# A change to a kernel

A Trainium2 kernel in raw Bass. Each change is traced through the code before it is run; then its result is given, and at the end why.

## The inputs

From the reference program:

~~~python
kernel_name = 'mk_xattn_ffn_d2_seqx_r8_2553f0'
~~~

The reference program's inputs, by name, type and shape:

~~~text
x: float32 [16, 64, 256]
ctx_512: float32 [16, 64, 64]
L0_ffn_router_w: float32 [8, 256]
L0_ffn_gate_w: float32 [8, 512, 256]
L0_ffn_up_w: float32 [8, 512, 256]
L0_ffn_down_w: float32 [8, 256, 512]
L1_xattn_Wq: float32 [2048, 256]
L1_xattn_w_kc_q: float32 [16, 128, 192]
L1_xattn_w_kc_kv: float32 [16, 128, 64]
L1_xattn_W_qr: float32 [16, 192, 64]
L1_xattn_W_kr: float32 [16, 64, 64]
L1_xattn_Wo: float32 [256, 2048]
L1_ffn_weight: float32 [256, 256]
L1_ffn_scale: float32 [256]
L1_ffn_expert_masks: float32 [32, 256, 256]
L1_ffn_router_w: float32 [32, 256]
~~~

## The kernel

This version passes the check below. Parts that the changes do not touch are left out, as marked.

~~~python
from contextlib import ExitStack
import numpy as np
import concourse.bass as bass
from concourse import mybir
F32, F32R, BF16, I16, I32, U32 = mybir.dt.float32, mybir.dt.float32r, mybir.dt.bfloat16, mybir.dt.int16, mybir.dt.int32, mybir.dt.uint32
ALU, ACT, AX = mybir.AluOpType, mybir.ActivationFunctionType, mybir.AxisListType
P = 128
NT = 8
H = 256
S = 64
NPAIR = 16
NKV = 8
# ... lines 13 to 24 left out
NE_D = 32
PACK = 8
B_BITS = 3
NPAIR_D = NE_D + NT - 1
# ... lines 29 to 40 left out
MASKS_EACH = 4
UNITS = [(0, 0), (0, 1), (2, 0), (2, 1), (1, 0), (1, 1)]
SBUF_BASE, SBUF_END = 16512, 229344
C_IOTA, C_ROW, C_TILE, C_KCOS, C_KSIN, C_QCOS = 0, 128, 129, 137, 201, 265
C_W = C_QCOS + 3 * 2 * S
# ... lines 46 to 76 left out
def build(nc, x, ctx_in, cst_in, sel_in, kv_in, router_w, ffn_w, fold_in,
          weight_t, scale, masks_t, router_dt, out):
    with ExitStack() as ctx:
        places = {}
        place = [SBUF_BASE]
        def sb(name, shape, dt=F32):
            n = int(np.prod(shape[1:])) * (2 if dt == BF16 else 4)
            at = place[0]
            place[0] = (at + n + 31) // 32 * 32
            places[name] = at
            return nc.alloc_sbuf_tensor_at(name, shape, dt, offset=at)
# ... lines 88 to 91 left out
        bank = [ctx.enter_context(nc.psum_tensor(f"bank{i}", [P, 512], F32)) for i in range(8)]
# ... lines 93 to 95 left out
        cst = sb("cst", [P, C_W])
# ... lines 97 to 104 left out
        ones = sb("ones", [P, P])
        ones_b = sb("ones_b", [P, P], BF16)
        before = sb("before", [P, P], BF16)
# ... lines 108 to 187 left out
        WE = sb("WE", [P, NE_D, 2 * H])
# ... lines 189 to 191 left out
        for u in range(NU):
            place[0] = places["WE"] + MASKS_EACH * FOLD_SLOT[u] * 4 * 2 * H
            end = place[0] + MASKS_EACH * 4 * 2 * H
            AW_hi.append(sb(f"AW_hi{u}", [P, 2, 2 * QD], F32R))
            AW_lo.append(sb(f"AW_lo{u}", [P, 2, 2 * QD], F32R))
            AW_full.append(over(f"AW_full{u}", f"AW_lo{u}", [P, 2, 2 * QD], F32))
            MW.append(sb(f"MW{u}", [P, 2, 2 * P]))
            assert place[0] <= end
        assert places["AW_hi1"] >= y_end
        folds = []
        for i, at in enumerate((b_place, places["xq32"], c_last + 4 * (F_W + R_W), c_last + 8 * (F_W + R_W), c_last,
                                b_place + 4 * (F_W + R_W), kvr_place)):
            place[0] = at
            folds.append(sb(f"fold{i}", [P, F_W + R_W]))
        assert places["fold3"] + 4 * (F_W + R_W) <= SBUF_END and places["fold1"] + 4 * (F_W + R_W) <= places["xg0"]
        assert places["fold6"] + 4 * (F_W + R_W) <= places["kvr2"]
        folds.append(folds[0])
        f_rot = [f[:, F_W:F_W + R_W] for f in folds]
        def fold_part(u, lo, n):
            return folds[u][:, lo:lo + 2 * n].rearrange("p (h n) -> p h n", h=2)
        f_wq, f_kcq, f_wo, f_kv = ([fold_part(u, lo, n) for u in range(NU)] for lo, n in ((0, H), (2 * H, QD), (2 * H + 2 * QD, H), (4 * H + 2 * QD, S)))
        place[0] = b_place
        roped = [sb(f"roped{i}", [P, 2, 512]) for i in range(4)]
        assert place[0] <= places["VW"]
        place[0] = kvr_place
        roped += [sb(f"roped{i}", [P, 2, 512]) for i in range(4, NUNIT)]
        assert place[0] <= places["kvr2"]
        place[0] = c_last
        w_raw = sb("w_raw", [P, 2, H])
        wT = sb("wT", [P, 2 * H])
        o_scale = sb("o_scale", [P, H])
        rdT = sb("rdT", [P, 2, NE_D])
        rd_c = sb("rd_c", [P, 2, NE_D])
        xT = [sb(f"xT{i}", [P, 2 * P]) for i in range(2)]
        pT_d = [sb(f"pT_d{i}", [P, 2 * P]) for i in range(2)]
        assert place[0] <= SBUF_END - 2 * 4 * NT * H
        place[0] = b_place
        pay = sb("pay", [P, NT, PAY])
        assert place[0] <= places["VW"]
        place[0] = places["VW"]
        dg = sb("dg", [P, NT, PAY])
        assert place[0] <= places["XNT_hi"]
        place[0] = places["XNT_hi"]
        acc = sb("acc", [P, NT, H])
        assert place[0] <= places["qrT"]
        place[0] = places["XN"]
        l_d = sb("l_d", [P, NT, NE_D])
# ... lines 239 to 247 stand in the diff
        slot_block = sb("slot_block", [P, NT], U32)
        first_e = sb("first_e", [P, NT])
        turns_at = sb("turns_at", [P, NT])
        row_id = sb("row_id", [P, NT])
        row_e = sb("row_e", [P, NT])
        pair_b = sb("pair_b", [P, 8 * NGROUP])
        packed = sb("packed", [P, 8 * NGROUP // PACK])
        pair_bi = sb("pair_bi", [P, 8 * NGROUP // PACK], U32)
        s_row = sb("s_row", [P, NT])
        s_rest = sb("s_rest", [P, 2, NT])
        s_parts = sb("s_parts", [P, 3, NT], BF16)
        s_sorted = sb("s_sorted", [P, NT])
        owner_d = sb("owner_d", [P, NT], U32)
        final_at = sb("final_at", [P, NT - 1], U32)
        less_top = sb("less_top", [P, NT])
        minus_half = sb("minus_half", [P, NT])
        l_sum = sb("l_sum", [P, NT])
        top_w = sb("top_w", [P, NT])
        l_exp = sb("l_exp", [P, NT, NE_D])
        assert place[0] <= places["XNT"]
        place[0] = places["qrT"]
        at_row_d = sb("at_row_d", [P, NT, P], BF16)
        of_block_d = sb("of_block_d", [P, 3, NT, NT], BF16)
        of_scale_d = sb("of_scale_d", [P, NT, 3, NT], BF16)
        at_pair = sb("at_pair", [P, 8 * NGROUP, NT - 1])
        row_w = sb("row_w", [P, NT, NE_D])
        assert place[0] <= places["probT"]
        place[0] = places["XNT"]
        dgT = sb("dgT", [P, NT, 2 * P])
        pT_d += xT
        assert place[0] <= SBUF_END
        x_tok = nc.dram_tensor("x_tok", (NT * P, PAY), F32).ap()
        x_rows = nc.dram_tensor("x_rows", (NT * P, XROW // 2), U32).ap()
        y_rows = nc.dram_tensor("y_rows", ((2 * NT + NBLK) * P, H), F32).ap()
        ctx_loaded, cst_loaded, out_stored = sem("ctx_loaded"), sem("cst_loaded"), sem("out_stored")
        rows_in = [sem(f"rows_in{i}") for i in range(NT // 2)]
        sel_loaded = sem("sel_loaded")
        consts_built, bconsts_built = sem("consts_built"), sem("bconsts_built")
        a_cleared, qn_ready, q_turned, qT_ready = sem("a_cleared"), sem("qn_ready"), sem("q_turned"), sem("qT_ready")
        nat_ready, nat_read = sem("nat_ready"), sem("nat_read")
        mx_ready, mx_turned, mxT_ready = sem("mx_ready"), sem("mx_turned"), sem("mxT_ready")
        scores_ready, probs_ready = sem("scores_ready"), sem("probs_ready")
        probs_turned, turned_read, table_loaded = sem("probs_turned"), sem("turned_read"), sem("table_loaded")
        pv_ready, pv_read, o_turned = sem("pv_ready"), sem("pv_read"), sem("o_turned")
# ... lines 292 to 325 left out
        pairs_ready, one_hots_ready, one_hots_summed, owner_d_ready = (
            sem(n) for n in ("pairs_ready", "one_hots_ready", "one_hots_summed", "owner_d_ready"))
# ... lines 328 to 331 left out
        dg_turned, dgT_ready, pT_ready, z_ready, z_added = (sem(n) for n in ("dg_turned", "dgT_ready", "pT_ready", "z_ready", "z_added"))
# ... lines 333 to 337 left out
        def inverse_root(dve, link, lo=0, hi=NT):
# ... lines 339 to 345 left out
        def positions(dve, link, R, start):
# ... lines 347 to 352 left out
            link(dve.tensor_scalar(blk, blk, MAGIC, MAGIC, ALU.add, ALU.subtract))
            link(dve.scalar_tensor_tensor(lo, blk, -float(P), pos, ALU.mult, ALU.add))
            link(dve.tensor_tensor(R.of_block[:, 0], blk[:, :, None].to_broadcast([P, n, R.n_blk]),
                                   cst[:, None, C_IOTA:C_IOTA + R.n_blk].to_broadcast([P, n, R.n_blk]), ALU.is_equal))
            for k in range(R.choices):
                c = slice(k * NT, (k + 1) * NT)
                dve.tensor_tensor(R.of_block[:, 1, c], R.of_block[:, 0, c],
                                  cst[:, C_TILE:C_TILE + NT, None].to_broadcast([P, NT, R.n_blk]), ALU.mult)
            dve.tensor_scalar(R.of_block[:, 2], R.of_block[:, 0], cst[:, C_ROW:C_ROW + 1], None, ALU.mult)
            for k in range(R.choices):
                c = slice(k * NT, (k + 1) * NT)
                dve.tensor_tensor(R.at_row[:, c], lo[:, c, None].to_broadcast([P, NT, P]),
                                  cst[:, None, C_IOTA:C_IOTA + P].to_broadcast([P, NT, P]), ALU.is_equal).then_inc(spots_ready, 1)
# ... lines 366 to 373 left out
        def count(pe, hot_of, n_e, B, done):
            hot = hot_of[:].rearrange("p t e -> p (t e)")
            n = NT * n_e
            for back in range(NT):
                pe.matmul(B[:, back * n_e:n], (ones_b if back else before)[:], hot[:, 0:n - back * n_e],
                          start=back == 0, stop=back == NT - 1, skip_group_check=True)
            for t in range(NT):
                mm = pe.matmul(B[:, n:n + n_e], ones_b[:], hot[:, t * n_e:(t + 1) * n_e],
                               start=t == 0, stop=t == NT - 1, skip_group_check=True)
# ... lines 383 to 396 left out
        def best(dve, link, R):
# ... lines 398 to 400 left out
            for t in range(NT):
                ins = dve.max_index(R.top_i[:, t, :], R.top[:, t, :], R.logits[:, t, :])
            link(ins)
        def mark(dve, link, R):
            link(dve.tensor_copy(R.top_f[:], R.top_i[:, :, 0:R.choices]))
            for k in range(R.choices):
                link(dve.tensor_tensor(R.hot[:, k], R.top_f[:, :, k:k + 1].to_broadcast([P, NT, R.n_e]),
                                       cst[:, None, C_IOTA:C_IOTA + R.n_e].to_broadcast([P, NT, R.n_e]), ALU.is_equal))
        @block.sync
        def _(sp):
# ... lines 411 to 426 left out
            sp.dma_start(cst[:], cst_in).then_inc(cst_loaded, 16)
# ... lines 428 to 467 left out
        def _(pool):
# ... lines 469 to 472 left out
            pool.memset(ones[:], 1.0).then_inc(consts_built, 1)
# ... lines 474 to 476 left out
            pool.memset(ones_b[:], 1.0).then_inc(bconsts_built, 1)
# ... lines 478 to 482 left out
            for dst, src in ((kvr2[:], ctx2), (kvr[:, :, 0, :], ctxn)):
                n = src.shape[1]
                r = rot[:, 0:n, :]
                cos = cst[:, None, C_KCOS:C_KCOS + S].to_broadcast([P, n, S])
                sin = cst[:, None, C_KSIN:C_KSIN + S].to_broadcast([P, n, S])
# ... lines 488 to 492 left out
            link(pool.tensor_scalar(spare[:], cst[:, C_IOTA:C_IOTA + NBLK], float(P), float(2 * NT * P), ALU.mult, ALU.add))
# ... lines 494 to 546 left out
        def _(pe):
# ... lines 548 to 561 left out
            def natural(t):
# ... lines 563 to 566 left out
                for kvhalf in range(2):
                    for bb in range(2):
                        for kvl in range(4):
                            mm = pe.matmul(bank[kvl][64 * bb:64 * bb + 64, kvhalf * 4 * S:(kvhalf + 1) * 4 * S],
                                           qT[t % 2][32 * kvl:32 * kvl + 32, kvhalf, bb * S:(bb + 1) * S],
                                           keys(t, kvl, bb, kvhalf), start=kvhalf == 0, stop=False, skip_group_check=True)
# ... lines 573 to 579 left out
            def total(e):
                pe.wait_ge(w_summed, e + 1)
                pe.wait_ge(mxT_ready, e + 1)
                pe.matmul(bank[7][:, 3 * P:3 * P + 3], ones[:], w_sum[e % 2][:], start=True, stop=True).then_inc(w_total, 1)
            def less_max(t):
                pe.wait_ge(mxT_ready, t + 1)
                pe.wait_ge(nat_read, 4 * t + 4)
                for kvl in range(4):
                    pe.matmul(bank[kvl][:], mxT[t % 2][:], negsel[:, kvl, :], start=False, stop=True,
                              skip_group_check=True).then_inc(scores_ready, 1)
# ... lines 590 to 814 left out
            def to_keys_outer(u, g):
# ... lines 816 to 819 left out
                for r in range(2):
                    for h, n, at in ((0, g, 0), (1, 2 + g, 192)):
                        pe.matmul(bank[2 + g][half(h, g) * S:(half(h, g) + 1) * S, :], MW[u][:, r, at:at + S], roped[n][:, r, :],
                                  start=r == 0, stop=False, skip_group_check=True)
            def to_keys_middle(u):
                pe.wait_ge(roped_ready, NUNIT * u + NUNIT + 2)
                pe.sem_inc(pe_waited, 1)
                for r in range(2):
                    for g in range(2):
                        for h in range(2):
                            at, to = h * S, half(h, g) * S
                            mm = pe.matmul(bank[2 + g][to:to + S, :], MW[u][at:at + S, r, S + at:2 * S + at], roped[4 + g][at:at + S, r, :],
                                           start=False, stop=r == 1, skip_group_check=True)
# ... lines 833 to 844 left out
                                       start=True, stop=True)
                mm.then_inc(s_ready, 1)
            def turn_probs(u):
                pe.wait_ge(prob_ready, 2 * u + 2)
                for t in range(NT):
                    if t % 4 == 0:
                        pe.wait_ge(ctxT_ready, 2 * u + t // 4 + 1)
                    mm = pe.transpose(bank[6 + t // 4][:, (t % 4) * P:(t % 4 + 1) * P], prob[:, t].rearrange("p h l -> p (h l)"), identf[:])
                    if t % 4 == 3:
                        mm.then_inc(prob_turned, 1)
            def contexts(u):
                pe.wait_ge(probT_ready, 2 * u + 2)
                pe.sem_inc(pe_waited, 1)
                for n in range(NT):
                    if n == NT // 2:
                        settle(mm, 2 * u + (3 if u < NU - 1 else 2))
                    lo, hi = (0, NT) if n < NT // 2 else (NT, 0)
                    for h, b in ((0, lo + 2 * (n % 4)), (1, hi + 2 * (n % 4)), (0, hi + 2 * (n % 4) + 1), (1, lo + 2 * (n % 4) + 1)):
                        at = place_of(h, b) * S
                        mm = pe.matmul(bank[6 + b // NT][h * S:(h + 1) * S, (b % NT) * S:(b % NT + 1) * S], kvr2[at:at + S, b, :],
                                       probT[at:at + S, b * S:(b + 1) * S], start=True, stop=True)
                mm.then_inc(c_ready, 1)
            pe.wait_ge(A_copied, 2 * (NU - 2))
            pe.wait_ge(V_done, NU)
            pe.wait_ge(M_copied, 2 * (NU - 2))
            pe.wait_ge(kvrT_ready, 2)
            for h in range(NT // 2):
                if h == 0:
                    pe.wait_ge(XN_ready, 2)
                if h == NT // 4:
                    pe.wait_ge(XN_acted, NT // 2)
                for k in range(2):
                    for t in range(2):
                        mm = pe.transpose(bank[h][:, (2 * k + t) * P:(2 * k + t + 1) * P],
                                          XN[:, 2 * h + t, k * P:(k + 1) * P], identf[:])
                mm.then_inc(rows_turned, 1)
            pe.wait_ge(XNT_split, NT // 4)
            def project_out(t, lo, hi):
                if t >= 4:
                    pe.wait_ge(x3_ready, t - 3)
                for u in range(lo, hi):
                    mm = pe.matmul(bank[t % 4][:, 0:H], ctxT[:, u, t * P:(t + 1) * P], VW[:, u, :], start=u == 0, stop=u == NU - 1)
                if hi == NU:
                    mm.then_inc(o_ready, 1)
            def count_d(t):
                pe.wait_ge(hot_d_ready, t + 1)
                n = (NT - t) * NE_D
# ... lines 892 to 897 stand in the diff
                pe.wait_ge(x3_ready, t + 1)
                if t >= 2:
                    pe.wait_ge(xT_ready, t - 1)
                for k in range(2):
                    mm = pe.transpose(bank[4 + t % 2][:, k * P:(k + 1) * P], pay[:, t, H + k * P:H + (k + 1) * P], identf[:])
                mm.then_inc(x3_turned, 1)
            def route(t):
                pe.wait_ge(xT_ready, t + 1)
                pe.wait_ge(rd_ready, 1)
                if t >= 1:
                    pe.wait_ge(l_copied, t)
                for k in range(2):
                    mm = pe.matmul(bank[6][:, 0:NE_D], xT[t % 2][:, k * P:(k + 1) * P], rd_c[:, k, :], start=k == 0, stop=k == 1)
                mm.then_inc(l_ready, 1)
            project(0, 0)
            project(0, 1)
            for u in range(NU):
                project(u, 2)
                project(u, 3)
                project(u, 4)
                to_keys_outer(u, 0)
                project(u, 5)
                to_keys_outer(u, 1)
                to_keys_middle(u)
                if u + 1 < NU:
                    project(u + 1, 0)
                    project(u + 1, 1)
                else:
                    pe.wait_ge(ctxT_ready, 2 * NU - 2)
                    project_out(0, 0, NU - 2)
                if u:
                    turn_probs(u - 1)
                scores(u)
                if u:
                    contexts(u - 1)
            project_out(1, 0, NU - 2)
            project_out(2, 0, NU - 2)
            turn_probs(NU - 1)
            project_out(3, 0, NU - 2)
            contexts(NU - 1)
            pe.wait_ge(ctxT_ready, 2 * NU + 2)
            pe.wait_ge(d_loaded, 48)
            for k in range(2):
                mm = pe.matmul(bank[7][:, 0:NE_D], ones[:], rdT[:, k, :], start=k == 0, stop=k == 1)
            mm.then_inc(rd_summed, 1)
            for t in range(4):
                project_out(t, NU - 2, NU)
                if t >= 1:
                    turn_x3(t - 1)
                if t >= 2:
                    route(t - 2)
            for t in range(4, NT):
                project_out(t, 0, NU // 2)
                turn_x3(t - 1)
                if t == 4:
                    route(2)
                if t >= 5:
                    count_d(t - 5)
                if t >= 6:
                    count_d(t - 3)
                project_out(t, NU // 2, NU)
                route(t - 1)
            turn_x3(NT - 1)
            count_d(5)
# ... lines 962 to 969 stand in the diff
            mm.then_inc(one_hots_summed, 1)
            def turn_rows_d(b):
                pe.wait_ge(*rows_back(b))
                if b >= 2:
                    pe.wait_ge(dgT_ready, b - 1)
                for k in range(2):
# ... lines 976 to 982 stand in the diff
                mm.then_inc(one_hots_summed, 1)
            def blocks_of(i):
                return pe.value_load(pair_bi[0:1, bass.ds(i, 1)], min_val=0, max_val=(1 << B_BITS * PACK) - 1)
            pe.wait_ge(WE_ready, NE_D)
            pe.sem_inc(z_ready, 4)
            pe.wait_ge(pairs_ready, 1)
            words = [blocks_of(i) for i in range(3)]
            sort_scales()
            turn_rows_d(0)
            turn_rows_d(1)
            for j in range(NPAIR_D):
                i, r = divmod(j, PACK)
                b = (words[i] >> (B_BITS * r)) & (NT - 1)
                e = ((j + NE_D) - b) & (NE_D - 1)
                pe.wait_ge(pT_ready, j + 1)
                pe.wait_ge(z_added, j + 1)
                for k in range(2):
                    mm = pe.matmul(bank[4 + r % 4][:, 0:H], pT_d[r % 4][:, k * P:(k + 1) * P],
                                   WE_k[:, bass.ds(e, 1), k, :].rearrange("p a o -> p (a o)"), start=k == 0, stop=k == 1)
                mm.then_inc(z_ready, 1)
                if j + 2 < NT:
                    turn_rows_d(j + 2)
                if r == PACK // 2 and len(words) < NGROUP:
                    words.append(blocks_of(len(words)))
        @block.scalar
        def _(act):
            def queries(t):
                act.wait_ge(q_turned, t + 1)
                act.activation(qT[t % 2][:].rearrange("p k n -> p (k n)"), bank[7][:, 0:2 * P], ACT.Copy).then_inc(qT_ready, 1)
            def exp(t, kvl):
                act.wait_ge(scores_ready, 4 * t + kvl + 1)
                if t:
                    act.wait_ge(probs_turned, 4 * t - 3 + kvl)
                act.activation(pnat[kvl][:], bank[kvl][:], ACT.Exp).then_inc(probs_ready, 1)
            def unturn_probs(t, kvl):
                act.wait_ge(probs_turned, 4 * t + kvl + 1)
                if t:
                    act.wait_ge(pv_ready, 2 * t - 1 + kvl // 2)
                act.activation(pT[kvl][:], bank[4 + kvl % 2][:], ACT.Copy).then_inc(turned_read, 1)
            def magnitudes(e, m):
                if m == 0:
                    act.wait_ge(raw_loaded[e % 3], 16 * (e // 3) + 16)
                    if e >= 2:
                        act.wait_ge(w_total, e - 1)
                ins = act.activation(W[:, e, m, :], raw[e % 3][:, m, :], ACT.Abs, accum_out=w_sum[e % 2][:, m:m + 1])
                if m == 2:
                    ins.then_inc(w_summed, 1)
            def outputs(t):
# ... lines 1031 to 1033 left out
                act.activation(o_sb[:], bank[6][:], ACT.Copy).then_inc(pv_read, 1)
            def unturn_x1(h):
                act.wait_ge(rows_turned, h + 1)
                act.activation(XNT[:, :, 2 * h * P:2 * (h + 1) * P], bank[h][:].rearrange("p (k n) -> p k n", k=2),
                               ACT.Copy).then_inc(rowsT_ready, 1)
# ... lines 1039 to 1061 left out
            act.activation(rT[:].rearrange("p k e -> p (k e)"), bank[4][:, 0:2 * NE], ACT.Copy).then_inc(r_ready, 1)
            unturn_x1(3)
            act.wait_ge(kv_turned, 1)
            for h in range(2):
                act.activation(kvrT[:, h * 512:(h + 1) * 512], bank[h][:], ACT.Copy).then_inc(kvrT_ready, 1)
            act.wait_ge(logits_ready, NT // 2)
            act.activation(RB.logits[:].rearrange("p t e -> p (t e)"), bank[5][:, 0:NT * NE], ACT.Copy).then_inc(logits_copied, 1)
# ... lines 1069 to 1080 left out
            def rows(j, par, r):
                act.wait_ge(xg_turned, j + 1)
                act.activation(xgT[par][:], bank[0].bitcast(BF16)[:, 0:H], ACT.Copy).then_inc(xgT_ready, 1)
                if j == 0:
                    act.wait_ge(block_w_ready, 1)
                act.activation(hs[r][:, 0:1], xg[r][:, H:H + 2].bitcast(F32), ACT.Copy, scale=block_w[:, 0, bass.ds(j, 1)]).then_inc(rows_read, 1)
# ... lines 1087 to 1093 left out
            def outputs(j):
# ... lines 1095 to 1097 left out
                act.activation(y[j % 4][:], bank[6][:, 0:H], ACT.Copy, scale=hs[j % 4][:, 5:6]).then_inc(y_copied, 1)
# ... lines 1099 to 1116 left out
            def fold(u):
                banks = [bank[i] for i in FOLD_BANKS[u]]
                for c in range(2):
                    act.wait_ge(A_ready, 2 * u + c + 1)
                    act.activation(AW_hi[u][:, c, :], banks[c][:, 0:2 * QD], ACT.Copy).then_inc(A_done, 1)
                if u >= 2:
                    for c in range(2):
                        act.activation(AW_full[u][:, c, :], banks[c][:, 0:2 * QD], ACT.Copy).then_inc(A_copied, 1)
                act.wait_ge(M_ready, u + 1)
                act.activation(VW[:, u, :], banks[2][:, 0:H], ACT.Copy).then_inc(V_done, 1)
                if u >= 2:
                    for r, keys in enumerate((banks[3][:, 0:2 * P], banks[2][:, 2 * P:4 * P])):
                        act.activation(MW[u][:, r, :], keys, ACT.Copy).then_inc(M_copied, 1)
# ... lines 1130 to 1132 left out
            def queries(u):
                for g in range(2):
                    act.wait_ge(keyed, 2 * u + g + 3)
                    act.wait_ge(s_ready, u + 1)
                    act.activation(qrT[:, g * 512:(g + 1) * 512], bank[2 + g][:], ACT.Copy).then_inc(qrT_ready, 1)
            def probs(u):
                for g in range(2):
                    act.wait_ge(prob_turned, 2 * u + g + 1)
                    act.wait_ge(c_ready, u + 1)
                    act.activation(probT[:, g * 512:(g + 1) * 512], bank[6 + g][:], ACT.Copy).then_inc(probT_ready, 1)
            def contexts(u):
                act.wait_ge(c_ready, u + 2)
                for g in range(2):
                    act.activation(ctxT[:, u, g * 512:(g + 1) * 512], bank[6 + g][:], ACT.Copy).then_inc(ctxT_ready, 1)
# ... lines 1147 to 1150 left out
                fold(u)
            act.wait_ge(scales_q_ready, 1)
            for t in range(NT // 2, NT):
                act.activation(XN[:, t, :], X[:, t, :], ACT.Identity, scale=rstd[:, t:t + 1], bias=less_mean_q[:, t:t + 1]).then_inc(XN_acted, 1)
            for h in range(NT // 2):
                act.wait_ge(rows_turned, NT // 2 + h + 1)
                act.activation(XNT_hi[:, :, 2 * h * P:2 * (h + 1) * P], bank[h][:].rearrange("p (k n) -> p k n", k=2),
                               ACT.Copy).then_inc(rowsT_ready, 1)
            for u in range(NU):
                queries(u)
                if u:
                    probs(u - 1)
                exp(u, 0)
                if u:
                    contexts(u - 1)
                exp(u, 1)
            probs(NU - 1)
            contexts(NU - 1)
            def copy_x3(t):
                act.wait_ge(x3_turned, t + 1)
                if t >= 2:
                    act.wait_ge(l_ready, t - 1)
                act.activation(xT[t % 2][:], bank[4 + t % 2][:, 0:2 * P], ACT.Copy).then_inc(xT_ready, 1)
            def copy_logits(t):
                act.wait_ge(l_ready, t + 1)
                act.activation(l_d[:, t, :], bank[6][:, 0:NE_D], ACT.Copy).then_inc(l_copied, 1)
            for t in range(4):
                copy_x3(t)
                if t >= 1:
                    copy_logits(t - 1)
            copy_logits(3)
            for t in range(4, NT):
                copy_x3(t)
                copy_logits(t)
            for batch, tiles in enumerate((range(FIRST_ROWS), range(FIRST_ROWS, NT))):
                act.wait_ge(scales_ready, batch + 1)
                for t in tiles:
                    act.activation(l_exp[:, t, :], l_d[:, t, :], ACT.Exp, scale=rstd[:, t:t + 1], bias=less_top[:, t:t + 1],
                                   accum_out=l_sum[:, t:t + 1]).then_inc(l_summed, 1)
            def rows_d(b):
                act.wait_ge(dg_turned, b + 1)
                act.activation(dgT[:, b, :], bank[b % 2][:, 0:2 * P], ACT.Copy).then_inc(dgT_ready, 1)
            def blocks_of(i):
                return act.value_load(pair_bi[0:1, bass.ds(i, 1)], min_val=0, max_val=(1 << B_BITS * PACK) - 1)
            act.wait_ge(pairs_ready, 1)
# ... lines 1196 to 1204 stand in the diff
                if r == PACK // 2 and len(words) < NGROUP:
                    words.append(blocks_of(len(words)))
        @block.vector
        def _(dve):
            link = Chain(dve, dve_chain)
            dve.memset(less_magic[:], -MAGIC)
            dve.memset(magic[:], MAGIC).then_inc(magic_set, 1)
            dve.memset(bank[6][:], 0.0).then_inc(a_cleared, 1)
            def statistics(tiles):
                for t in tiles:
                    ins = dve.bn_stats(stats[:, t, :], X[:, t, :])
                link(ins)
            def aggregate():
                for t in range(NT):
                    ins = dve.bn_aggr(mv[:, t, :], stats[:, t, :])
                link(ins)
                link(dve.tensor_scalar(var[:], mv[:, :, 1], EPS, None, ALU.add))
                inverse_root(dve, link)
            def query_scale(lo, hi):
                for t in range(lo, hi):
                    ins = dve.bn_aggr(mv[:, t, :], stats[:, t, :])
                link(ins)
                link(dve.tensor_scalar(var[:, lo:hi], mv[:, lo:hi, 1], EPS, None, ALU.add))
                inverse_root(dve, link, lo, hi)
                link(dve.tensor_scalar(rstd_q[:, lo:hi], rstd[:, lo:hi], Q_SCALE, None, ALU.mult))
            def queries(t):
                if t >= 2:
                    dve.wait_ge(q_turned, t - 1)
                dve.tensor_scalar(qn[t % 2][:], X[:, t, :], mv[:, t, 0:1], rstd_q[:, t:t + 1], ALU.subtract,
                                  ALU.mult).then_inc(qn_ready, 1)
            def maxima(t, kvl):
                dve.wait_ge(nat_ready, 4 * t + kvl + 1)
                dve.tensor_reduce(mx[:, kvl, :], bank[kvl][:].rearrange("p (h s) -> p h s", s=S), AX.X, ALU.max).then_inc(nat_read, 1)
            def split_max(t):
                dve.wait_ge(nat_read, 4 * t + 4)
                if t:
                    dve.wait_ge(mx_turned, t)
                m = mx[:].rearrange("p a h -> p (a h)")
                link(dve.tensor_copy(mx_parts[:, 0, :], m))
                link(dve.tensor_tensor(mx_rest[:], m, mx_parts[:, 0, :], ALU.subtract))
                link(dve.tensor_copy(mx_parts[:, 1, :], mx_rest[:]))
                dve.tensor_tensor(mx_parts[:, 2, :], mx_rest[:], mx_parts[:, 1, :], ALU.subtract).then_inc(mx_ready, 1)
            def unturn_max(t):
                dve.wait_ge(mx_turned, t + 1)
                if t >= 2:
# ... lines 1250 to 1284 left out
            for t in range(NT):
# ... lines 1286 to 1304 left out
                if t == NT - 2:
# ... lines 1306 to 1308 left out
                    dve.tensor_scalar(r_raw[:], r_raw[:], r_mv[:, 0:1], None, ALU.subtract).then_inc(r_centred, 1)
            add_att(NT - 1)
            def normalise():
                aggregate()
                dve.sem_inc(roots_ready, 1)
                for t in range(NT // 2):
                    ins = dve.tensor_scalar(XN[:, t, :], X[:, t, :], mv[:, t, 0:1], rstd[:, t:t + 1], ALU.subtract, ALU.mult)
# ... lines 1316 to 1332 left out
            link(dve.tensor_tensor(gate[:, 0, :], RB.top[:, :, 1], RB.top[:, :, 0], ALU.subtract))
# ... lines 1334 to 1342 left out
            link(dve.tensor_scalar(n_blocks, n_blocks, MAGIC, MAGIC, ALU.add, ALU.subtract))
            link(dve.tensor_tensor_scan(upto, ones[:, 0:NE], n_blocks, 0.0, ALU.mult, ALU.add))
            link(dve.tensor_tensor(start, upto, n_blocks, ALU.subtract))
            positions(dve, link, RB, start)
            link(dve.tensor_tensor(below[:], upto[:, None, :].to_broadcast([P, NBLK, NE]),
                                   cst[:, C_IOTA:C_IOTA + NBLK, None].to_broadcast([P, NBLK, NE]), ALU.is_le))
# ... lines 1349 to 1352 left out
            link(dve.tensor_tensor(below[:], block_e[:, :, None].to_broadcast([P, NBLK, NE]),
                                   cst[:, None, C_IOTA:C_IOTA + NE].to_broadcast([P, NBLK, NE]), ALU.is_equal))
# ... lines 1355 to 1367 left out
            dve.tensor_scalar(slot_f[:, 0, :], bank[7][:, 0:NBLK], 0.0, cst[:, C_ROW:C_ROW + 1], ALU.is_ge, ALU.mult)
# ... lines 1369 to 1400 left out
            def fold(u):
                banks = [bank[i] for i in FOLD_BANKS[u]]
                for c in range(2):
                    dve.wait_ge(A_done, 2 * u + c + 1)
                    dve.tensor_tensor(AW_lo[u][:, c, :], banks[c][:, 0:2 * QD], AW_hi[u][:, c, :].bitcast(F32),
                                      ALU.subtract).then_inc(A_split, 1)
# ... lines 1407 to 1410 left out
            def split_rest(u):
                dve.wait_ge(A_copied, 2 * (u - 2) + 2)
                dve.tensor_tensor(AW_lo[u][:], AW_full[u][:], AW_hi[u][:].bitcast(F32), ALU.subtract).then_inc(A_less, 1)
            def rope(u, n):
# ... lines 1415 to 1418 left out
                for r in range(2):
                    at = C_QCOS + (2 * c + r) * S
                    ins = dve.tensor_tensor(roped[n][:, r, :].rearrange("p (b s) -> p b s", s=S), src,
                                            cst[:, None, at:at + S].to_broadcast([P, 8, S]), ALU.mult)
                ins.then_inc(roped_ready, 1)
            def less_max(u, h):
# ... lines 1425 to 1429 left out
                dve.tensor_tensor(prob[:, :, h, :], src, s_stat[:, h, 0, :, None].to_broadcast([P, NT, S]), ALU.subtract).then_inc(s_less, 1)
# ... lines 1431 to 1440 left out
                dve.scalar_tensor_tensor(X[:, t, :], yg[:, t, 1, :], gate[:, 1, t:t + 1], X[:, t, :],
                                         ALU.mult, ALU.add).then_inc(x2_ready, 1)
                dve.wait_ge(x2_ready, t + 1)
                link(dve.bn_stats(stats[:, t, :], X[:, t, :]))
            aggregate()
            dve.scalar_tensor_tensor(less_mean_q[:], mv[:, :, 0], -1.0, rstd[:], ALU.mult, ALU.mult).then_inc(scales_q_ready, 1)
            dve.wait_ge(M_ready, 4)
            for t in range(NT // 2):
                ins = dve.tensor_scalar(XN[:, t, :], X[:, t, :], mv[:, t, 0:1], rstd[:, t:t + 1], ALU.subtract, ALU.mult)
            ins.then_inc(XN_ready, 1)
            for h in range(NT // 2):
                dve.wait_ge(rowsT_ready, NT // 2 + h + 1)
                dve.tensor_tensor(XNT_lo[:, :, 2 * h * P:2 * (h + 1) * P], bank[h][:].rearrange("p (k n) -> p k n", k=2),
                                  XNT_hi[:, :, 2 * h * P:2 * (h + 1) * P].bitcast(F32), ALU.subtract).then_inc(XNT_split, 1)
            def ternary():
                dve.wait_ge(d_loaded, 48)
                link(dve.tensor_scalar(w_raw[:], w_raw[:], 2.0, MAGIC, ALU.mult, ALU.add))
                link(dve.tensor_scalar(w_raw[:], w_raw[:], MAGIC, 1.0, ALU.subtract, ALU.min))
                link(dve.tensor_scalar(w_raw[:], w_raw[:], -1.0, None, ALU.max))
                dve.tensor_tensor(wT[:].rearrange("p (k o) -> p k o", k=2), w_raw[:], o_scale[:, None, :].to_broadcast([P, 2, H]),
                                  ALU.mult).then_inc(wT_ready, 1)
            rope(0, 0)
            rope(0, 1)
            for u in range(NU):
                for n in (2, 3, 4):
                    rope(u, n)
                if u:
                    by_sum(u - 1, 0)
                rope(u, 5)
                if u:
                    by_sum(u - 1, 1)
                else:
                    ternary()
                if u + 1 < NU:
                    rope(u + 1, 0)
                    rope(u + 1, 1)
                if u + 2 < NU:
                    split_rest(u + 2)
                for h in range(2):
                    less_max(u, h)
            for h in range(2):
                by_sum(NU - 1, h)
            dve.tensor_scalar(row_id[:], cst[:, C_TILE:C_TILE + NT], cst[:, C_ROW:C_ROW + 1], None, ALU.add)
            dve.wait_ge(rd_summed, 1)
            dve.scalar_tensor_tensor(rd_c[:], bank[7][:, None, 0:NE_D].to_broadcast([P, 2, NE_D]), -1.0 / H, rdT[:],
# ... lines 1486 to 1493 stand in the diff
                dve.tensor_scalar(var[:, lo:hi], mv[:, lo:hi, 1], EPS, None, ALU.add).then_inc(var_ready, 1)
            def scales(batch, lo, hi):
                dve.wait_ge(root_ready, batch + 1)
                dve.scalar_tensor_tensor(less_top[:, lo:hi], top_d[:, lo:hi, 0], -1.0, rstd[:, lo:hi], ALU.mult, ALU.mult).then_inc(scales_ready, 1)
            def centre(lo, hi):
                for t in range(lo, hi):
                    ins = dve.bn_aggr(mv[:, t, :], stats[:, t, :])
                link(ins)
                for t in range(lo, hi):
                    dve.tensor_scalar(pay[:, t, 0:H], pay[:, t, H:2 * H], mv[:, t, 0:1], None, ALU.subtract).then_inc(centred, 1)
            for t in range(NT):
                dve.wait_ge(o_ready, t + 1)
                dve.tensor_tensor(pay[:, t, H:2 * H], X[:, t, :], bank[t % 4][:, 0:H], ALU.add).then_inc(x3_ready, 1)
                if t in (2, 3, 4):
                    best_d(t - 2)
                if t >= 4:
                    best_d(t - 1)
                dve.wait_ge(x3_ready, t + 1)
                link(dve.bn_stats(stats[:, t, :], pay[:, t, H:2 * H]))
                if t == 4:
                    centre(0, 2)
                if t == 5:
                    centre(2, FIRST_ROWS)
                    variances(0, FIRST_ROWS)
                if t == 6:
                    scales(0, 0, FIRST_ROWS)
                    centre(FIRST_ROWS, 7)
                if t == 7:
                    centre(7, NT)
# ... lines 1523 to 1535 stand in the diff
            link(dve.tensor_scalar(slot_block[:], slot_u[:], 7, None, ALU.logical_shift_right))
            of_block, of_tile, of_token = (of_block_d[:, i] for i in range(3))
            link(dve.tensor_tensor(of_block, slot_block[:, :, None].to_broadcast([P, NT, NT]),
# ... lines 1539 to 1547 stand in the diff
            dve.wait_ge(one_hots_summed, 1)
            dve.tensor_copy(owner_d[:], bank[2][:, 0:NT]).then_inc(owner_d_ready, 1)
            link(dve.tensor_tensor(turns_at[:], first_e[:], cst[:, C_IOTA:C_IOTA + NT], ALU.add))
            link(dve.tensor_scalar(final_at[:], turns_at[:, 1:NT], 4.0, None, ALU.add))
            n = 8 * NGROUP
            link(dve.tensor_tensor(at_pair[:], cst[:, C_IOTA:C_IOTA + n, None].to_broadcast([P, n, NT - 1]),
                                   turns_at[:, None, 1:NT].to_broadcast([P, n, NT - 1]), ALU.is_ge))
            link(dve.tensor_reduce(pair_b[:], at_pair[:], AX.X, ALU.add))
            of = pair_b[:].rearrange("p (g r) -> p g r", r=PACK)
            total = of[:, :, 0]
            for r in range(1, PACK):
                into = packed[:] if r < PACK - 1 else pair_bi[:]
                link(dve.scalar_tensor_tensor(into, of[:, :, r], float(1 << B_BITS * r), total, ALU.mult, ALU.add))
                total = into
            dve.sem_inc(pairs_ready, 1)
            dve.sem_inc(z_added, 4)
            dve.wait_ge(l_summed, NT)
            link(dve.reciprocal(top_w[:], l_sum[:]))
            link(dve.tensor_tensor(s_row[:], rstd[:], top_w[:], ALU.mult))
            hi, mid, lo = (s_parts[:, i, :] for i in range(3))
            link(dve.tensor_copy(hi, s_row[:]))
            link(dve.tensor_tensor(s_rest[:, 0], s_row[:], hi, ALU.subtract))
            link(dve.tensor_copy(mid, s_rest[:, 0]))
            link(dve.tensor_tensor(lo, s_rest[:, 0], mid, ALU.subtract))
            dve.tensor_tensor(of_scale_d[:], of_block[:, :, None, :].to_broadcast([P, NT, 3, NT]),
                              s_parts[:].rearrange("p k t -> p t k")[:, :, :, None].to_broadcast([P, NT, 3, NT]), ALU.mult).then_inc(one_hots_ready, 1)
            link(dve.tensor_tensor(base_d[:], ends, row_id[:, :, None].to_broadcast([P, NT, NE_D]), ALU.is_le))
            link(dve.tensor_reduce(row_e[:], base_d[:], AX.X, ALU.add))
            link(dve.tensor_tensor(row_w[:], row_e[:, :, None].to_broadcast([P, NT, NE_D]),
                                   cst[:, None, C_IOTA:C_IOTA + NE_D].to_broadcast([P, NT, NE_D]), ALU.is_equal))
            row_w_flat = row_w[:].rearrange("p b e -> p (b e)")
            def blocks_of(i):
                return dve.value_load(pair_bi[0:1, bass.ds(i, 1)], min_val=0, max_val=(1 << B_BITS * PACK) - 1)
            words = [blocks_of(0)]
            dve.wait_ge(one_hots_summed, 2)
            link(dve.tensor_reduce(s_sorted[:], bank[3][:, 0:3 * NT].rearrange("p (k b) -> p b k", k=3), AX.X, ALU.add))
            link(dve.tensor_tensor(row_w[:], row_w[:], s_sorted[:, :, None].to_broadcast([P, NT, NE_D]), ALU.mult))
            dve.wait_ge(acc_cleared, 1)
            for j in range(NPAIR_D):
                i, r = divmod(j, PACK)
                if j < NT:
                    dve.wait_ge(*rows_back(j))
                b = (words[i] >> (B_BITS * r)) & (NT - 1)
                at = acc[:, bass.ds(b, 1), :] if r % 2 else dg[:, bass.ds(b, 1), H:2 * H]
                at = at.rearrange("p a o -> p (a o)")
                weight = row_w_flat[:, bass.ds(b * (NE_D - 1) + j, 1)]
                dve.wait_ge(z_ready, j + 5)
# ... lines 1595 to 1598 left out
def constants():
    c = np.zeros((P, C_W), np.float32)
    p = np.arange(P)
    c[:, C_IOTA:C_IOTA + P] = np.arange(P)
# ... lines 1603 to 1623 left out
    one = np.where(row % 32 == head, 0xBF80, 0).astype(np.uint16)
    return np.repeat(one, S, axis=1).view(np.float32)
# ... lines 1626 to 1657 left out
LAYOUTS = {
# ... lines 1659 to 1661 left out
    "L1_ffn_weight": (P, 2 * H), "L1_ffn_scale": (P, H), "L1_ffn_expert_masks": (NE_D, P, 2 * H), "L1_ffn_router_w": (P, 2 * NE_D),
# ... lines 1663 to 1680 left out
    args.append(nc.dram_tensor("out_0_dram", (NT * P, H), F32, kind="ExternalOutput").ap())
# ... lines 1682 to 1684 left out
~~~

## The check

Each version is built for the chip and then run in the instruction-level simulator with its race detector on. The run must end, and the outputs must be finite and agree with the reference within bounds. A version can fail by a data race, a semaphore race, a deadlock, NaN or inf, wrong values, a read of memory that it has not written, or a refusal by the build. The simulator fills memory that was never written with NaN and refuses most reads of bytes that still belong to an earlier tile.

## Change 1, to the kernel above

~~~diff
--- before.py
+++ after.py
@@ -239,9 +239,10 @@
         top_d = sb("top_d", [P, NT, 8])
         top_i_d = sb("top_i_d", [P, NT, 8], U32)
         hot_d = sb("hot_d", [P, NT, NE_D], BF16)
+        below_d = sb("below_d", [P, NT, NE_D], BF16)
         base_d = sb("base_d", [P, NT, NE_D])
         picked_d = sb("picked_d", [P, NT, NE_D])
-        counts_d = sb("counts_d", [P, 2, NE_D])
+        counts_d = sb("counts_d", [P, NE_D])
         slot_d = sb("slot_d", [P, NT])
         slot_u = sb("slot_u", [P, NT], U32)
         slot_lo = sb("slot_lo", [P, NT], U32)
@@ -892,6 +893,8 @@
                 pe.matmul(bank[7][:, t * NE_D:(t + 1) * NE_D], before[:], hot_d[:, t, :], start=t == 0, stop=True, skip_group_check=True)
                 mm = pe.matmul(bank[7][:, (t + 1) * NE_D:(NT + 1) * NE_D], ones_b[:],
                                hot_d[:, t:t + 1, :].to_broadcast([P, NT - t, NE_D]), start=t == 0, stop=True, skip_group_check=True)
+                mm = pe.matmul(bank[7][:, 0:NT * NE_D], ones_b[:], below_d[:, t:t + 1, :].to_broadcast([P, NT, NE_D]),
+                               start=False, stop=True, skip_group_check=True)
                 if t == NT - 1:
                     mm.then_inc(counted_d, 1)
             def turn_x3(t):
@@ -962,8 +965,9 @@
             count_d(6)
             route(NT - 1)
             count_d(7)
-            pe.wait_ge(one_hots_ready, 1)
             for t in range(NT):
+                if t % 4 == 0:
+                    pe.wait_ge(one_hots_ready, t // 4 + 1)
                 for part in (1, 2):
                     mm = pe.matmul(bank[2][:, 0:NT], at_row_d[:, t, :], of_block_d[:, part, t, :],
                                    start=t == 0 and part == 1, stop=t == NT - 1 and part == 2)
@@ -976,7 +980,7 @@
                     mm = pe.transpose(bank[b % 2][:, k * P:(k + 1) * P], dg[:, b, k * P:(k + 1) * P], identf[:])
                 mm.then_inc(dg_turned, 1)
             def sort_scales():
-                pe.wait_ge(one_hots_ready, 2)
+                pe.wait_ge(one_hots_ready, 3)
                 for t in range(NT):
                     mm = pe.matmul(bank[3][:, 0:3 * NT], at_row_d[:, t, :], of_scale_d[:, t].rearrange("p k b -> p (k b)"),
                                    start=t == 0, stop=t == NT - 1)
@@ -1196,9 +1200,15 @@
             words = [blocks_of(i) for i in range(2)]
             for j in range(NPAIR_D):
                 i, r = divmod(j, PACK)
+                if j == 0:
+                    act.wait_ge(dg_turned, 1)
+                    act.wait_ge(z_ready, 1)
+                    act.activation(pT_d[0][:], bank[0][:, 0:2 * P], ACT.Copy).then_inc(pT_ready, 1)
                 if j < NT:
                     rows_d(j)
                     act.wait_ge(dgT_ready, j + 1)
+                if j == 0:
+                    continue
                 b = (words[i] >> (B_BITS * r)) & (NT - 1)
                 act.wait_ge(z_ready, j + 1)
                 act.activation(pT_d[r % 4][:], dgT[:, bass.ds(b, 1), :].rearrange("p a n -> p (a n)"), ACT.Copy).then_inc(pT_ready, 1)
@@ -1486,8 +1496,10 @@
                                      ALU.mult, ALU.add).then_inc(rd_ready, 1)
             def best_d(t):
                 dve.wait_ge(l_copied, t + 1)
-                link(dve.max(top_d[:, t, :], l_d[:, t, :]))
-                link(dve.max_index(top_i_d[:, t, :], top_d[:, t, :], l_d[:, t, :]))
+                l = l_d[:, t, :]
+                link(dve.max(top_d[:, t, :], l))
+                link(dve.max_index(top_i_d[:, t, :], top_d[:, t, :], l))
+                dve.tensor_tensor(below_d[:, t, :], top_i_d[:, t, 0:1].to_broadcast([P, NE_D]), cst[:, C_IOTA:C_IOTA + NE_D], ALU.is_lt)
                 dve.tensor_tensor(hot_d[:, t, :], top_i_d[:, t, 0:1].to_broadcast([P, NE_D]), cst[:, C_IOTA:C_IOTA + NE_D],
                                   ALU.is_equal).then_inc(hot_d_ready, 1)
             def variances(lo, hi):
@@ -1523,13 +1535,7 @@
                     variances(FIRST_ROWS, NT)
             best_d(NT - 1)
             dve.wait_ge(counted_d, 1)
-            end, start = (counts_d[:, i, :] for i in range(2))
-            n_tok = bank[7][:, NT * NE_D:(NT + 1) * NE_D]
-            link(dve.tensor_tensor_scan(end, ones[:, 0:NE_D], n_tok, 0.0, ALU.mult, ALU.add))
-            link(dve.tensor_tensor(start, end, n_tok, ALU.subtract))
-            link(dve.tensor_tensor(base_d[:], bank[7][:, 0:NT * NE_D].rearrange("p (t e) -> p t e", e=NE_D),
-                                   start[:, None, :].to_broadcast([P, NT, NE_D]), ALU.add))
-            link(dve.tensor_tensor(picked_d[:], hot_d[:], base_d[:], ALU.mult))
+            link(dve.tensor_tensor(picked_d[:], hot_d[:], bank[7][:, 0:NT * NE_D].rearrange("p (t e) -> p t e", e=NE_D), ALU.mult))
             link(dve.tensor_reduce(slot_d[:], picked_d[:], AX.X, ALU.add))
             link(dve.tensor_copy(slot_u[:], slot_d[:]))
             dve.tensor_scalar(slot_lo[:], slot_u[:], P - 1, None, ALU.bitwise_and)
@@ -1539,9 +1545,12 @@
                                    cst[:, None, C_IOTA:C_IOTA + NT].to_broadcast([P, NT, NT]), ALU.is_equal))
             dve.tensor_tensor(of_tile, of_block, cst[:, C_TILE:C_TILE + NT, None].to_broadcast([P, NT, NT]), ALU.mult)
             dve.tensor_scalar(of_token, of_block, cst[:, C_ROW:C_ROW + 1], None, ALU.mult)
-            dve.tensor_tensor(at_row_d[:], slot_lo[:, :, None].to_broadcast([P, NT, P]),
-                              cst[:, None, C_IOTA:C_IOTA + P].to_broadcast([P, NT, P]), ALU.is_equal).then_inc(one_hots_ready, 1)
+            for t in (0, 4):
+                dve.tensor_tensor(at_row_d[:, t:t + 4], slot_lo[:, t:t + 4, None].to_broadcast([P, 4, P]),
+                                  cst[:, None, C_IOTA:C_IOTA + P].to_broadcast([P, 4, P]), ALU.is_equal).then_inc(one_hots_ready, 1)
             scales(1, FIRST_ROWS, NT)
+            end = counts_d[:]
+            link(dve.tensor_tensor_scan(end, ones[:, 0:NE_D], bank[7][:, NT * NE_D:(NT + 1) * NE_D], 0.0, ALU.mult, ALU.add))
             ends = end[:, None, :].to_broadcast([P, NT, NE_D])
             link(dve.tensor_tensor(picked_d[:], ends, cst[:, C_TILE:C_TILE + NT, None].to_broadcast([P, NT, NE_D]), ALU.is_le))
             link(dve.tensor_reduce(first_e[:], picked_d[:], AX.X, ALU.add))
~~~

### Trace

1. Hunks in order.
- SBUF: new `below_d` [P,8,32] BF16, and `counts_d` drops from [P,2,32] to [P,32].
- `count_d`: a third matmul into `bank[7][:, 0:256]`, `start=False`.
- PE owner sum: `one_hots_ready` waited as 1 at t=0 and 2 at t=4.
- `sort_scales`: waits for 3 instead of 2.
- ACT: at j=0 `pT_d[0]` is filled straight from `bank[0]`, then `continue`.
- `best_d`: writes `below_d` before `hot_d`.
- DVE: scan, `start` and `base_d` removed before `picked_d`, which now multiplies `hot_d` by bank 7.
- DVE: `at_row_d` written in two halves, each incrementing. The scan moves after `scales(1, ...)`.

2. Space. `below_d` adds 8*32*2 = 512 bytes per partition and `counts_d` gives back 128, so growth is 384 bytes. The region ends under `assert place[0] <= places["XNT"]`. The full total cannot be formed because several sizes are in left-out lines. The growth is small.

3. Is `below_d` complete when PE reads it? `best_d(t)` writes `below_d[:, t, :]`, then `hot_d[:, t, :]` with `.then_inc(hot_d_ready, 1)`. Both are on the VectorE queue, which the Trainium skill calls strict FIFO. `count_d(t)` opens with `pe.wait_ge(hot_d_ready, t + 1)`. The reads of `top_i_d` follow a `link` on `max_index`. The order is t=0; 1,3; 2,4; 5; 6; 7, and `best_d` goes in ascending t, so each slice exists by then.

4. Arithmetic intended. `below_d` is 1 where `top_i < e`. Ones times this, summed over all t, gives each column block the number of tokens whose expert is below e, which is the old exclusive `start`. With `before` times hot_t plus the hot counts of earlier tiles, columns 0:256 should hold the old `base_d`. Largest value is at most 1024, exact in FP32.

5. Do the PSUM bits carry that sum? For t=0 the three matmuls are:
- A: `bank[7][:, 0:32]`, `before[:]` by `hot_d[:, 0]`, `start=True`. Bits of bank 7 cleared, then set for columns 0..31.
- B: `bank[7][:, 32:288]`, `ones_b`, also `start=t == 0`, hence True. A start matmul clears the bits of the whole 2 KiB bank on the quadrants it writes, not merely its own columns (the Trainium skill's PSUM page). Afterwards columns 32..287 are set and columns 0..31 are clear, with A's data still in place.
- C (new): `bank[7][:, 0:256]`, `start=False`. Where a bit is clear the matmul overwrites. Columns 0..31 therefore receive only the `below_d` count, and A's result is gone. Columns 32..255 accumulate properly.

6. Is the clear really bank-wide in this program? `natural` issues kvhalf=0 with `start=True` on columns 0:256 and kvhalf=1 with `start=False` on 256:512 of the same bank, which `less_max` wrote with `stop=True` for the previous tile. Its correctness for t>=1 depends on the first start clearing the other half. So the bank-wide rule is in force. Before the change A's columns were never written again: t=1 writes 32:64 and 64:288, t=7 writes 224:256 and 256:288. The second start was harmless then.

7. Remaining trips. t=1: 32:64 with `start=False` adds to B's count; C adds to 0:256, bits now set. t=7: likewise, then `counted_d`. Nothing restores A. Final columns 0..31 hold only the expert start, with no rank among tile 0's tokens.

8. Consequence. `picked_d = hot_d * bank7`, `slot_d` is its sum. Every token of tile 0 choosing expert e gets slot start[e]. There are 128 tokens over 32 experts, so by pigeonhole collisions are unavoidable unless each expert got at most one, which is impossible. `owner_d` is built from `at_row_d` by `of_block_d` summed: a shared slot gets the sum of the token numbers, and empty slots get 0. `s_sorted` sums the scales of colliding tokens. Rows are gathered and returned under wrong owners. The final store and any prefill of `out` are in left-out lines, so whether missing rows show as stale, zero or NaN, or whether a summed owner passes 1023, cannot be read. Values feeding computation are finite: slots are integers in 0..1023 and the scales are finite sums.

9. Moved scan of `bank[7][:, 256:288]`. Could PE overwrite bank 7 first? The next writer is `bank[4 + r % 4]` at j=3. It is preceded by `pe.wait_ge(pairs_ready, 1)`, and DVE increments that after `pair_bi`, which depends through `first_e` on the scan. Closed. The scan takes `ones` from SBUF and one PSUM operand, as before, so the one-PSUM-input rule is kept. So does the new `picked_d`.

10. `one_hots_ready`. Increments are 1 after rows 0..3, 2 after rows 4..7, 3 after `of_scale_d`. `of_tile` and `of_token` precede the first on the same FIFO queue. PE waits 1, 2, then 3, and all three come from DVE in sequence. No mismatch.

11. ACT j=0. The old path took b from word 0. `pair_b[0]` counts t in 1..7 with `turns_at[t] = first_e + t <= 0`, which is none, so b=0 and `dgT[:, 0]` equals bank 0's transposed tile. `act.wait_ge(dg_turned, 1)` covers the read, and `z_ready` 1 is kept. PE's `turn_rows_d(2)` reuses bank 0 only after `dgT_ready` 1, incremented by `rows_d(0)`, which follows the new copy on the strict FIFO ScalarE queue. `continue` skips no word load, since that needs r == 4.

12. Weighing. Synchronisation and operands stand on the printed lines. The certain fault is matmul B's second start at t=0 followed by the new non-start matmul over columns 0..31. It raises no error by itself and destroys tile 0's ranks on every schedule. The forecast is wrong output rows. NaN from rows never stored, or an out-of-range owner, is the lesser alternative and depends on unprinted lines.

Verdict before the run: it gives wrong values (chance of passing: 4 in 100).

### Result

The version failed with a data race.

~~~text
RaceCondition: Single-core race (core 0)
WRITE(out_0_dram) without proper synchronization with prior op WRITE(out_0_dram) that updates out_stored to 16, but this WRITE only waited on out_stored >= 0. Both are SDMA packets (numbered per (queue, engine) ring, over the whole run, in the order their producers registered them): prior is packet #54 on SWDGE queue 0 (qPoolDynamic) engine 7; current is packet #55 on SWDGE queue 0 (qPoolDynamic) engine 3: different SDMA engines of one queue, and nothing but a waited semaphore orders packets across engines. Remedy: wait the earlier DMA's semaphore before issuing the later one, or keep every pa [cut]
Prior Instruction I-732 :  PL DMACopy out=[dt.float32@out_0_dram_set:[[256, 1024], [1, 256]]] in=[dt.float32@dg_227_set+256:[[4096, 128], [1, 256]], dt.uint32@owner_d_252_set:[[8, 128], [1, 1]], R[Pool_last_index_730]] queue=qPoolDynamic mode=Copy oob_is_err=True cce_op=AluOpType.bypass single_packet=False ant_dge_precooked=False  update:S[out_stored]+=16
Current Instruction I-747 :  PL DMACopy out=[dt.float32@out_0_dram_set:[[256, 1024], [1, 256]]] in=[dt.float32@dg_227_set+768:[[4096, 128], [1, 256]], dt.uint32@owner_d_252_set+1:[[8, 128], [1, 1]], R[Pool_last_index_745]] queue=qPoolDynamic mode=Copy oob_is_err=True cce_op=AluOpType.bypass single_packet=False ant_dge_precooked=False  update:S[out_stored]+=16
~~~

## Trying a fix

Step 5 found the fault: matmul B's second start. Repeated or empty slots leave equal rows in `owner_d` columns 0 and 1, so I-732 and I-747, packets #54 and #55 on engines 7 and 3, hit one output row, unordered by `out_stored >= 0`. The message is cut after "every pa".

~~~diff
--- before.py
+++ after.py
@@ -893,5 +893,5 @@
                 pe.matmul(bank[7][:, t * NE_D:(t + 1) * NE_D], before[:], hot_d[:, t, :], start=t == 0, stop=True, skip_group_check=True)
                 mm = pe.matmul(bank[7][:, (t + 1) * NE_D:(NT + 1) * NE_D], ones_b[:],
-                               hot_d[:, t:t + 1, :].to_broadcast([P, NT - t, NE_D]), start=t == 0, stop=True, skip_group_check=True)
+                               hot_d[:, t:t + 1, :].to_broadcast([P, NT - t, NE_D]), start=False, stop=True, skip_group_check=True)
                 mm = pe.matmul(bank[7][:, 0:NT * NE_D], ones_b[:], below_d[:, t:t + 1, :].to_broadcast([P, NT, NE_D]),
                                start=False, stop=True, skip_group_check=True)
~~~

At t=0 the `before` matmul still clears the bank's bits, so the second matmul overwrites columns 32 to 287 and the third adds to columns 0 to 255, tile 0's ranks included. Slots are then distinct, `owner_d` is a permutation, and the two scatters share no row. No count or size changes. The remaining risk is a fault hidden behind this one, in the split one-hots or the direct `pT_d[0]` copy; steps 9, 10 and 11 hold there. Chance of passing: 91 in 100.

The patched version passed the check.

The pass confirms that keeping columns 0 to 31 accumulating removes the race, and the outputs agree; the patched version was not run on a chip. The patch cures the fault, adds no order and gives up no part of the change. That equal owners make both scatters meet is inferred, since the scatter's lines are left out. The split one-hots and the direct `pT_d[0]` copy ran only together with the rest.

## Why change 1 failed

The deciding rule is the one that step 5 names: a start clears the written-bits of the whole bank in the quadrants written, and a matmul without start overwrites where a bit is clear. Before the change no later matmul wrote tile 0's columns. That the checker compares the actual rows is inferred from the pass with no scatter line changed. A chip would be harmed too: wrong owners, and unordered writes to one row (not run).

The trace in hindsight. Steps 5 and 6, which decide the cause, hold. Step 8 found that slots collide and that `owner_d` then holds sums and zeros, but followed this only into values, missing rows and owners past 1023, and step 12 ranked wrong output first. `owner_d` is also an index: `owner_d_ready` is raised right after its copy, and the message shows rows stored block by block, one column of `owner_d` each. The DMA page of the Trainium skill says that nothing orders DMAs across the 16 engines; a waited semaphore does. Stores that rely on distinct owners therefore race once owners repeat. The code that issues the scatter is left out, but the question of duplicate destinations between blocks could be put from `owner_d` alone. Step 12's "Synchronisation and operands stand on the printed lines" covers only those lines: by the message the later output store waited for no earlier one (`out_stored >= 0`), so these stores likely need distinct values in `owner_d`, which step 8 had just found to repeat.

To carry over. When an accumulating matmul is added over columns that earlier matmuls in the bank already wrote, check that no later start cleared their written-bits. If the damaged result is a scatter index, ask whether stores that were disjoint now share rows, before forecasting wrong values.
